# A change to a kernel

A Trainium2 kernel in Tile for eight cores. Each change is traced through the code before it is run; then its result is given, and at the end why.

## The inputs

From the reference program:

~~~python
kernel_name = 'mk_adj_preln_d1_adj_r2_3937d6'
_drawn_inputs = setup_float32
def setup_float32(seed: int=0):
    np.random.seed(seed)
    _w = jnp.asarray
    def _rec_inputs():
        import jax
        import jax.numpy as jnp
        _gk = jax.random.key(0)
        x = 7.22e-05 + 1 * jax.random.normal(jax.random.fold_in(_gk, 1), (8, 2048, 128), jnp.float32)
        _a = jax.random.bernoulli(jax.random.fold_in(_gk, 2), 0.000976562, (2048, 2048))
        _a = jnp.logical_or(_a, jnp.swapaxes(_a, -1, -2))
        _a = jnp.logical_or(_a, jnp.eye(2048, dtype=bool))
        _af = _a.astype(jnp.float32)
        _af = _af * jax.random.uniform(jax.random.fold_in(_gk, 3), (2048, 2048), jnp.float32, 0.05, 0.119748)
        adj = _af
        return (x, adj)
    x, adj = _rec_inputs()
    def _L0_gnn_setup():
        import jax, jax.numpy as jnp
        import numpy as np
        B, N, F_IN, F_OUT = (8, 2048, 128, 128)
        key = jax.random.key(0)
        k1, k2, k3 = jax.random.split(key, 3)
        H = jax.random.normal(k1, (B, N, F_IN), dtype=jnp.float32)
        W = jax.random.normal(k2, (F_IN, F_OUT), dtype=jnp.float32) * (1.0 / np.sqrt(F_IN))
        A = jax.random.normal(k3, (N, N), dtype=jnp.float32) * (1.414 * np.sqrt(2.0 / (N + N)))
        return {'H': H, 'W': W, 'A': A}
    _L0_gnn_all = _L0_gnn_setup()
    _L0_gnn_in = {k: v for k, v in _L0_gnn_all.items() if k in ('W',)}
    del _L0_gnn_all
    return {'x': x, 'adj': adj, 'L0_gnn_W': _L0_gnn_in['W']}
def setup_float32(seed=0):
    import zlib
    import numpy as np
    out = dict(_drawn_inputs(seed))
    spreads = {}
    factors = {}
    for name, (base, spread) in spreads.items():
        noise = np.random.default_rng([zlib.crc32(name.encode()), seed]).standard_normal(out[name].shape)
        drawn = base * np.exp(spread * noise) if base else spread * noise
        out[name] = jnp.asarray(drawn.astype(out[name].dtype))
    for name, factor in factors.items():
        out[name] = (out[name] * factor).astype(out[name].dtype)
    return out
def setup_inputs():
    return {k: jnp.asarray(v).astype(jnp.bfloat16) for k, v in setup_float32(0).items()}
~~~

## The kernel

This version passes the check below.

~~~python
from concourse import bass, mybir
from concourse.libnrt import ArmIdentity, get_dma_mask_from_physical
from concourse.masks import make_identity
F32 = mybir.dt.float32
BF = mybir.dt.bfloat16
ALU = mybir.AluOpType
ACT = mybir.ActivationFunctionType
AX = mybir.AxisListType
ET = mybir.EngineType
B, N, F = 8, 2048, 128
NR = 8
NB = N // NR
T = 16
EPS = 1e-5
N_ARMS = 512
WARM1 = 20
WARM2 = 12
TINY = 2e-35
def input_shard_spec():
    return {"x": (None, ("core_a", "core_b", "hbm"), None)}
def _chip_of(arm):
    base = arm.logical - arm.logical % 8
    chip = {}
    for k in range(N_ARMS):
        a = ArmIdentity(k, n=N_ARMS)
        if base <= a.logical < base + 8 and a.node_id_4 == arm.node_id_4:
            chip[a.logical - base] = a.pa
    assert len(chip) == 8 and all(p.rid == arm.pa.rid for p in chip.values())
    return chip
def _plan():
    plan = {}
    for k in range(N_ARMS):
        arm = ArmIdentity(k, n=N_ARMS)
        chip = _chip_of(arm)
        masks = {r: get_dma_mask_from_physical(chip[r].phys, chip[0].phys) for r in range(1, NR)}
        plan[arm.logical, arm.node_id_4] = (arm.logical % 8, chip[0], masks)
    return plan
PLAN = _plan()
def kernel(tc, ins, outs):
    nc = tc.nc
    x, adj, W = ins["x"], ins["adj"], ins["L0_gnn_W"]
    out = outs[0]
    from contextlib import ExitStack
    with ExitStack() as st:
        pool = st.enter_context(tc.sbuf_pool(name="sb", bufs=1))
        psa = st.enter_context(tc.psum_pool(name="psa", bufs=6))
        psb = st.enter_context(tc.psum_pool(name="psb", bufs=2))
        tmpp = st.enter_context(tc.sbuf_pool(name="tmpp", bufs=3))
        def bank():
            return psa.tile([128, 512], F32, name="bank")
        def side():
            return psb.tile([128, 512], F32, name="side")
        H = [pool.tile([128, T, F], BF, name=f"H{b}") for b in range(B)]
        G = [pool.tile([128, NR, 2 * F], BF, name=f"G{b}") for b in range(B - 1)]
        O = [pool.tile([128, 2 * F], BF, name=f"O{b}") for b in range(B - 1)]
        G7 = [tc.dram_tile([NR, 128, F], BF, name=f"G7{h}") for h in range(2)]
        O7 = [pool.tile([128, F], BF, name=f"O7{h}") for h in range(2)]
        PA = pool.tile([128, NR, T], F32, name="PA")
        tcc = st.enter_context(
            tc.collective(
                replica_groups=[list(range(8))],
                shared_outs=[h[:] for h in H] + [g[:] for g in G] + [g[:, :, :] for g in G7] + [PA[:]],
                sems=20,
            )
        )
        sem_d, sem_lh, sem_lo = tcc.sems[17:20]
        xs = pool.tile([128, B, 2, F], BF, name="xs")
        xf = xs[:].rearrange("p b j f -> p b (j f)")
        xv = x[:, :, :].rearrange("b (p j) f -> p b (j f)", j=2)
        for k in range(2):
            nc.scalar.dma_start(out=xf[:, 2 * k : 2 * k + 2, :], in_=xv[:, 2 * k : 2 * k + 2, :])
        w = pool.tile([F, F], BF, name="w")
        nc.scalar.dma_start(out=w[:], in_=W[:, :])
        p_sp = nc.sync.partition_id()
        p_dve = nc.vector.partition_id()
        acol = pool.tile([128, T, NB], BF, name="acol")
        arow = [pool.tile([128, N], BF, name=f"arow{i}") for i in range(2)]
        acol_src = adj[:, bass.ds(p_sp * NB, NB)].rearrange("(p t) n -> p t n", t=T)
        for i in range(2):
            nc.sync.dma_start(out=arow[i][:], in_=adj[bass.ds(p_sp * NB + 128 * i, 128), :])
        CUTS = tuple(range(0, T + 2, 2))
        for lo, hi in zip(CUTS, CUTS[1:]):
            nc.sync.dma_start(out=acol[:, lo:hi, :], in_=acol_src[:, lo:hi, :])
        nc.sync.dma_start(out=xf[:, 4:8, :], in_=xv[:, 4:8, :])
        st.enter_context(tc.manual_schedule(engines={ET.DVE, ET.PE, ET.Activation, ET.Pool}))
        ident = pool.tile([128, 128], BF, name="ident")
        make_identity(nc, ident[:])
        junk = pool.tile([128, 256], BF, name="junk")
        nc.vector.memset(junk[:], 0.0)
        def warm(n, ps):
            for _ in range(n):
                nc.tensor.matmul(ps[:, 0:NB], junk[:, 0:128], junk[:], start=True, stop=True)
        epst = pool.tile([128, 1], F32, name="epst")
        nc.vector.memset(epst[:], EPS)
        tiny = pool.tile([128, 1], F32, name="tiny")
        nc.vector.memset(tiny[:], TINY)
        dummy = pool.tile([128, 1], F32, name="dummy")
        nc.scalar.activation(out=dummy[:], in_=epst[:], func=ACT.Sqrt)
        sel = pool.tile([128, NB], BF, name="sel")
        nc.vector.tensor_copy(
            out=sel[:].rearrange("k (q t) -> k q t", t=T),
            in_=ident[:, bass.ds(p_dve * 16, 16)].unsqueeze(2).to_broadcast([128, 16, T]),
        )
        neg = pool.tile([128, 8], F32, name="neg")
        nc.vector.tensor_reduce(
            out=neg[:], in_=ident[:].rearrange("p (q e) -> p e q", e=8), axis=AX.X, op=ALU.add, negate=True
        )
        neg7 = pool.tile([128, T], F32, name="neg7")
        nc.vector.tensor_reduce(
            out=neg7[:], in_=ident[:].rearrange("p (q t) -> p t q", t=T), axis=AX.X, op=ALU.add, negate=True
        )
        x7 = pool.tile([128, 2, F], BF, name="x7")
        hw7 = pool.tile([128, 2, F], BF, name="hw7")
        warm(WARM1, side())
        stt = pool.tile([128, 2 * B, 6], F32, name="stats")
        small = {n: pool.tile([128, 2 * B], F32, name=n) for n in ("mean", "df", "v4", "rs")}
        c = pool.tile([128, B, 2, F], BF, name="c")
        cT = pool.tile([128, B, NB], BF, name="cT")
        hw = pool.tile([128, B, 2, F], BF, name="hw")
        def stats(b, j):
            nc.vector.bn_stats(out=stt[:, 2 * b + j, :], in_=xs[:, b, j, :])
        def moments(b, stage):
            mean, df, v4, _ = [small[n][:, 2 * b : 2 * b + 4] for n in ("mean", "df", "v4", "rs")]
            q = stt[:, 2 * b : 2 * b + 4, :]
            if stage == 0:
                nc.vector.tensor_tensor(out=df, in0=q[:, :, 1], in1=q[:, :, 4], op=ALU.subtract)
                nc.vector.tensor_tensor(out=v4, in0=q[:, :, 2], in1=q[:, :, 5], op=ALU.add)
                nc.vector.tensor_tensor(out=mean, in0=q[:, :, 1], in1=q[:, :, 4], op=ALU.add)
            elif stage == 1:
                nc.vector.tensor_tensor(out=df, in0=df, in1=df, op=ALU.mult)
                nc.vector.tensor_scalar(out=mean, in0=mean, scalar1=-0.5, scalar2=None, op0=ALU.mult)
            else:
                nc.vector.scalar_tensor_tensor(out=v4, in0=v4, scalar=4.0 / F, in1=df, op0=ALU.mult, op1=ALU.add)
        def deviation(b):
            v4 = small["v4"][:, 2 * b : 2 * b + 4]
            nc.scalar.activation(out=v4, in_=v4, func=ACT.Sqrt, bias=epst[:], scale=0.25)
        def inverse(b):
            nc.vector.reciprocal(out=small["rs"][:, 2 * b : 2 * b + 4], in_=small["v4"][:, 2 * b : 2 * b + 4])
        def normalize(b, j, eng):
            k = 2 * b + j
            eng.tensor_scalar(
                out=c[:, b, j, :], in0=xs[:, b, j, :], scalar1=small["mean"][:, k : k + 1],
                scalar2=small["rs"][:, k : k + 1], op0=ALU.add, op1=ALU.mult,
            )
        def center(b, j):
            k = 2 * b + j
            nc.vector.tensor_scalar(
                out=c[:, b, j, :], in0=xs[:, b, j, :], scalar1=small["mean"][:, k : k + 1], scalar2=0.0,
                op0=ALU.add, op1=ALU.max,
            )
        def flip(b0):
            ps = side()
            for k in range(4):
                nc.tensor.matmul(
                    ps[:, 128 * k : 128 * k + 128], c[:, b0 + k // 2, k % 2, :], ident[:], start=True, stop=True
                )
            return ps
        def rectify(b, ps, k):
            nc.scalar.activation(
                out=cT[:, b, :].rearrange("f (p j) -> f j p", j=2),
                in_=ps[:, NB * k : NB * k + NB].rearrange("f (j p) -> f j p", j=2), func=ACT.Relu,
            )
        def own(b, j):
            return cT[:, b, :].rearrange("f (p j) -> f j p", j=2)[:, j, :]
        def times_w(b, ps, k):
            for j in range(2):
                o = NB * k + 128 * j
                nc.tensor.matmul(ps[:, o : o + 128], own(b, j), w[:], start=True, stop=True)
        def scale_hw(b0, ps):
            for k in range(4):
                b, j = b0 + k // 2, k % 2
                rs = small["rs"][:, 2 * b + j : 2 * b + j + 1]
                src = ps[k // 2][:, 128 * j : 128 * j + 128]
                if k < 2:
                    nc.scalar.activation(out=hw[:, b, j, :], in_=src, func=ACT.Copy, scale=rs)
                else:
                    nc.vector.tensor_scalar(out=hw[:, b, j, :], in0=src, scalar1=rs, scalar2=None, op0=ALU.mult)
        def keep_hw(b, ps, k):
            nc.scalar.copy(out=hw[:, b, :, :], in_=ps[:, NB * k : NB * k + NB].rearrange("p (j f) -> p j f", j=2))
        def send_h(b):
            inc = tcc.remote_dma_broadcast_einops(
                H[b][:], hw[:, b, :, :], remote_sem=tcc.sems[b], local_sem=sem_lh,
                repeat="R (q e) j f -> S (R q) (e j) f", sizes={"e": 8, "j": 2},
            )
            tcc.wait_inc(tcc.sems[b], inc, acquire=[H[b][:]])
        S = pool.tile([128, T, NB], BF, name="S")
        P = pool.tile([128, T], F32, name="P")
        PAIRS = [(0, 2), (2, 4), (4, 6), (6, 8), (8, 10), (10, 12), (12, 13), (13, 14), (14, 15), (15, 16)]
        banks = {}
        def rows(i, g):
            lo, hi = PAIRS[g]
            if i == 0:
                banks[g] = side() if g in (6, 7) else bank()
            art = arow[i][:].rearrange("p (m t) -> p m t", t=T)
            for t in range(lo, hi):
                o = NB * (t - lo) + 128 * i
                nc.tensor.matmul(
                    banks[g][:, o : o + 128], art[:, :, t], ident[:], start=(i == 0 and t == lo), stop=False
                )
        def cols(g, act):
            lo, hi = PAIRS[g]
            ps = banks[g]
            nc.tensor.matmul(ps[:, 0 : NB * (hi - lo)], ident[:], acol[:, lo:hi, :], start=False, stop=True)
            for t in range(lo, hi):
                src = ps[:, NB * (t - lo) : NB * (t - lo) + NB]
                if act:
                    nc.scalar.activation(out=S[:, t, :], in_=src, func=ACT.Relu, accum_out=P[:, t : t + 1])
                else:
                    nc.vector.tensor_scalar(
                        out=S[:, t, :], in0=src, scalar1=0.0, scalar2=0.0, op0=ALU.max, op1=ALU.add,
                        accum_out=P[:, t : t + 1],
                    )
        for b, j in ((0, 0), (0, 1), (1, 0), (1, 1)):
            stats(b, j)
        moments(0, 0)
        stats(2, 0)
        moments(0, 1)
        moments(0, 2)
        deviation(0)
        for b in (0, 1):
            for j in range(2):
                center(b, j)
        inverse(0)
        stats(2, 1)
        stats(3, 0)
        stats(3, 1)
        f0 = flip(0)
        rectify(0, f0, 0)
        rectify(1, f0, 1)
        for g in range(4):
            rows(0, g)
        g01 = [side(), side()]
        for b in range(2):
            times_w(b, g01[b], 0)
        for k in range(3):
            moments(2, k)
        scale_hw(0, g01)
        deviation(2)
        inverse(2)
        for b in (2, 3):
            for j in range(2):
                normalize(b, j, nc.gpsimd)
        send_h(0)
        for g in range(4, 6):
            rows(0, g)
        for g in range(3):
            rows(1, g)
        cols(0, False)
        rows(1, 3)
        cols(1, True)
        for g in range(4, 6):
            rows(1, g)
        cols(2, False)
        for i in range(2):
            rows(i, 6)
        cols(3, True)
        for i in range(2):
            rows(i, 7)
        cols(4, False)
        cols(5, True)
        for i in range(2):
            rows(i, 8)
        cols(6, False)
        cols(7, False)
        for i in range(2):
            rows(i, 9)
        cols(8, True)
        cols(9, False)
        f2 = flip(2)
        rectify(2, f2, 0)
        rectify(3, f2, 1)
        g2 = side()
        spare = bank()
        warm(3, spare)
        times_w(2, g2, 0)
        warm(1, spare)
        times_w(3, g2, 1)
        keep_hw(2, g2, 0)
        keep_hw(3, g2, 1)
        pinc = tcc.remote_dma_broadcast_einops(
            PA[:], P[:], remote_sem=sem_d, local_sem=sem_lh, repeat="R p t -> S p R t",
        )
        tcc.wait_inc(sem_d, pinc, acquire=[PA[:]])
        send_h(1)
        send_h(2)
        send_h(3)
        for b, j in ((4, 0), (4, 1), (5, 0), (5, 1)):
            stats(b, j)
        moments(4, 0)
        warm(WARM2, spare)
        dsum = pool.tile([128, T], F32, name="dsum")
        dl = pool.tile([128, T], F32, name="dl")
        nc.vector.tensor_reduce(out=dsum[:], in_=PA[:].rearrange("p r t -> p t r"), axis=AX.X, op=ALU.add)
        nc.scalar.activation(out=dsum[:], in_=dsum[:], func=ACT.Sqrt, bias=tiny[:])
        moments(4, 1)
        moments(4, 2)
        stats(6, 0)
        for lo, hi in ((0, 3), (3, T)):
            nc.vector.reciprocal(out=dl[:, lo:hi], in_=dsum[:, lo:hi])
        deviation(4)
        y = {}
        def product(b, j, t):
            if t == 0:
                y[b, j] = bank()
            nc.tensor.matmul(
                y[b, j][:, 0:F], L[t][:].rearrange("k (p j) -> k j p", j=2)[:, j, :], H[b][:, t, :],
                start=(t == 0), stop=(t == T - 1),
            )
        nd = pool.tile([128, 2], F32, name="nd")
        nd7 = pool.tile([128, 2], F32, name="nd7")
        dd = pool.tile([128, 2, T], BF, name="dd")
        def split_degrees():
            nc.vector.tensor_copy(out=dd[:, 0, :], in_=dl[:])
            nc.vector.tensor_tensor(out=dd[:, 1, :], in0=dl[:], in1=dd[:, 0, :], op=ALU.subtract)
        def own_degrees():
            ps = bank()
            rhs = dd[:].rearrange("k a t -> k (a t)")
            nc.tensor.matmul(
                ps[:, 0 : 2 * T], sel[:].rearrange("k (p j) -> k j p", j=2)[:, 0, :], rhs, start=True, stop=True
            )
            for h in range(2):
                o = 2 * T * (h + 1)
                nc.tensor.matmul(
                    ps[:, o : o + 2 * T], sel[:, 128 * h : 128 * h + 128], rhs, start=True, stop=True
                )
            pick = pool.tile([128, 2, 2, 8], F32, name="pick")
            pick7 = pool.tile([128, 2, 2, T], F32, name="pick7")
            for a in range(2):
                nc.vector.tensor_tensor(
                    out=pick[:, :, a, :], in0=ps[:, T * a : T * a + T].rearrange("p (e j) -> p j e", j=2),
                    in1=neg[:].unsqueeze(1).to_broadcast([128, 2, 8]), op=ALU.mult,
                )
            nc.vector.tensor_reduce(out=nd[:], in_=pick[:].rearrange("p j a e -> p j (a e)"), axis=AX.X, op=ALU.add)
            nc.vector.tensor_tensor(
                out=pick7[:].rearrange("p h a t -> p (h a) t"),
                in0=ps[:, 2 * T : 6 * T].rearrange("p (h t) -> p h t", t=T),
                in1=neg7[:].unsqueeze(1).to_broadcast([128, 4, T]), op=ALU.mult,
            )
            nc.vector.tensor_reduce(out=nd7[:], in_=pick7[:].rearrange("p h a t -> p h (a t)"), axis=AX.X, op=ALU.add)
        def last_hw():
            ps = side()
            for h in range(2):
                nc.tensor.matmul(
                    ps[:, F * h : F * h + F], cT[:, B - 1, 128 * h : 128 * h + 128], w[:], start=True, stop=True
                )
            nc.scalar.copy(out=hw7[:], in_=ps[:, 0 : 2 * F].rearrange("p (h f) -> p h f", h=2))
        outv = out[:, :, :].rearrange("b (r p j) f -> b p r (j f)", r=NR, j=2)
        tmps = {}
        def post(b, j):
            if b not in tmps:
                tmps[b] = tmpp.tile([128, 2, F], F32, name="tmp")
            nc.vector.scalar_tensor_tensor(
                out=tmps[b][:, j, :], in0=y[b, j][:, 0:F], scalar=nd[:, j : j + 1], in1=hw[:, b, j, :],
                op0=ALU.mult, op1=ALU.add,
            )
        def close(b, js):
            lo, hi = js
            nc.vector.scalar_tensor_tensor(
                out=O[b][:, F * lo : F * hi], in0=tmps[b][:, lo:hi, :].rearrange("p j f -> p (j f)"), scalar=0.0,
                in1=xf[:, b, F * lo : F * hi], op0=ALU.max, op1=ALU.add,
            )
        def keep(b):
            nc.scalar.dma_start(out=outv[b, :, 0, :], in_=O[b][:])
        def gather(b):
            sem = tcc.sems[B + b]
            for arm in tc.SwitchCoreId([ET.Pool, ET.SP], n=N_ARMS):
                rank, root, masks = PLAN[arm.logical, arm.node_id_4]
                if rank == 0:
                    tcc.wait_inc(sem, sum(m.bit_count() for m in masks.values()), acquire=[G[b][:]])
                    nc.sync.dma_start(out=outv[b, :, 1:, :], in_=G[b][:, 1:, :])
                else:
                    tcc.remote_dma(
                        G[b][:, rank, :], O[b][:], remote_sem=sem, local_sem=sem_lo,
                        pid=root.pnc, routing_id=root.rid, dma_engine_mask=masks[rank],
                    )
        out7 = out[B - 1].rearrange("(r h m) f -> r h m f", r=NR, h=2)
        outg = out[B - 1].rearrange("(r h m) f -> h r (m f)", r=NR, h=2)
        def half(h):
            yh = bank()
            for t in range(T):
                nc.tensor.matmul(
                    yh[:, 0:F], L[t][:, 128 * h : 128 * h + 128],
                    H[B - 1][:, t, :], start=(t == 0), stop=(t == T - 1),
                )
            return yh
        def finish_half(h, yh):
            tmp = tmpp.tile([128, F], F32, name="tmp7")
            nc.vector.scalar_tensor_tensor(
                out=tmp[:], in0=yh[:, 0:F], scalar=nd7[:, h : h + 1], in1=hw7[:, h, :], op0=ALU.mult, op1=ALU.add,
            )
            nc.vector.scalar_tensor_tensor(
                out=O7[h][:], in0=tmp[:], scalar=0.0, in1=x7[:, h, :], op0=ALU.max, op1=ALU.add,
            )
        def keep_half(h):
            nc.scalar.dma_start(out=out7[0, h], in_=O7[h][:])
        def gather_half(h):
            sem = tcc.sems[2 * B - 1 + h]
            for arm in tc.SwitchCoreId([ET.Pool, ET.SP], n=N_ARMS):
                rank, root, masks = PLAN[arm.logical, arm.node_id_4]
                if rank == 0:
                    tcc.wait_inc(sem, sum(m.bit_count() for m in masks.values()), acquire=[G7[h][:, :, :]])
                    nc.sync.dma_start(out=outg[h, 1:, :], in_=G7[h][1:, :, :].rearrange("r m f -> r (m f)"))
                else:
                    tcc.remote_dma(
                        G7[h][rank, :, :], O7[h][:], remote_sem=sem, local_sem=sem_lo,
                        pid=root.pnc, routing_id=root.rid, dma_engine_mask=masks[rank],
                    )
                    if h == 1:
                        tcc.wait_inc(
                            sem_lo, (B + 1) * masks[rank].bit_count(),
                            acquire_for_writing=[o[:] for o in O + O7], block_collective=True,
                        )
        def finish(b):
            post(b, 0)
            post(b, 1)
            close(b, (0, 2))
        def batch(b):
            for t in range(T):
                for j in range(2):
                    product(b, j, t)
        L = [pool.tile([128, NB], BF, name=f"L{t}") for t in range(T)]
        for t in range(T):
            if t in (3, 6, 9, 12, 15):
                nc.scalar.activation(out=L[t][:], in_=S[:, t, :], func=ACT.Copy, scale=dl[:, t : t + 1])
            else:
                nc.vector.tensor_scalar(
                    out=L[t][:], in0=S[:, t, :], scalar1=dl[:, t : t + 1], scalar2=None, op0=ALU.mult
                )
            for j in range(2):
                product(0, j, t)
            if t == 0:
                inverse(4)
                for b in (4, 5):
                    for j in range(2):
                        normalize(b, j, nc.gpsimd)
            if t == 14:
                f4 = flip(4)
        g4 = side()
        for b in (4, 5):
            rectify(b, f4, b - 4)
        nc.scalar.dma_start(out=x7[:], in_=x[B - 1].rearrange("(h m) f -> m h f", h=2))
        split_degrees()
        stats(6, 1)
        stats(7, 0)
        stats(7, 1)
        for k in range(3):
            moments(6, k)
        for t in range(T):
            if t == 1:
                times_w(4, g4, 0)
                keep_hw(4, g4, 0)
                send_h(4)
            if t == 3:
                times_w(5, g4, 1)
                keep_hw(5, g4, 1)
                deviation(6)
                send_h(5)
            if t == 4:
                own_degrees()
                inverse(6)
                for j in range(2):
                    normalize(6, j, nc.vector)
                    normalize(7, j, nc.gpsimd)
            if t == 14:
                f6 = flip(6)
                g6 = side()
                for b in (6, 7):
                    rectify(b, f6, b - 6)
            for j in range(2):
                product(1, j, t)
        finish(0)
        gather(0)
        for t in range(T):
            if t == 4:
                for b in (6, 7):
                    times_w(b, g6, b - 6)
                    keep_hw(b, g6, b - 6)
                last_hw()
            for j in range(2):
                product(2, j, t)
        finish(1)
        keep(0)
        keep(1)
        gather(1)
        send_h(6)
        send_h(7)
        batch(3)
        finish(2)
        keep(2)
        gather(2)
        for b in range(4, B - 1):
            batch(b)
            finish(b - 1)
            keep(b - 1)
            gather(b - 1)
        y7 = half(0)
        finish(B - 2)
        keep(B - 2)
        gather(B - 2)
        finish_half(0, y7)
        keep_half(0)
        gather_half(0)
        y7 = half(1)
        finish_half(1, y7)
        keep_half(1)
        tcc.wait_inc(
            sem_lh, 9 * nc.gpsimd.remote_dma_broadcast_local_sem_inc,
            acquire_for_writing=[hw[:], P[:]], block_collective=True,
        )
        gather_half(1)
~~~

## The check

Each version is built for the chip and then run in the instruction-level simulator with its race detector on. The run must end, and the outputs must be finite and agree with the reference within bounds. A version can fail by a data race, a semaphore race, a deadlock, NaN or inf, wrong values, a read of memory that it has not written, or a refusal by the build. The simulator fills memory that was never written with NaN and refuses most reads of bytes that still belong to an earlier tile. Tile gives a tile its slot at its first write; tiles of one tag take their slots in the order in which the code first writes them, while other ready work may be reordered; a deadlock over slots is found when the kernel is built.

## Change 1, to the kernel above

~~~diff
--- before.py
+++ after.py
@@ -236,16 +236,16 @@
             moments(2, k)
         scale_hw(0, g01)
         deviation(2)
+        for g in range(4, 6):
+            rows(0, g)
+        for g in range(3):
+            rows(1, g)
+        cols(0, False)
         inverse(2)
         for b in (2, 3):
             for j in range(2):
                 normalize(b, j, nc.gpsimd)
         send_h(0)
-        for g in range(4, 6):
-            rows(0, g)
-        for g in range(3):
-            rows(1, g)
-        cols(0, False)
         rows(1, 3)
         cols(1, True)
         for g in range(4, 6):
@@ -435,6 +435,7 @@
                         normalize(b, j, nc.gpsimd)
             if t == 14:
                 f4 = flip(4)
+        deviation(6)
         g4 = side()
         for b in (4, 5):
             rectify(b, f4, b - 4)
@@ -446,32 +447,31 @@
         for k in range(3):
             moments(6, k)
         for t in range(T):
-            if t == 1:
-                times_w(4, g4, 0)
-                keep_hw(4, g4, 0)
-                send_h(4)
-            if t == 3:
-                times_w(5, g4, 1)
-                keep_hw(5, g4, 1)
-                deviation(6)
-                send_h(5)
-            if t == 4:
+            if t == 2:
                 own_degrees()
                 inverse(6)
                 for j in range(2):
                     normalize(6, j, nc.vector)
                     normalize(7, j, nc.gpsimd)
-            if t == 14:
-                f6 = flip(6)
-                g6 = side()
-                for b in (6, 7):
-                    rectify(b, f6, b - 6)
+            if t == 4:
+                times_w(4, g4, 0)
+                keep_hw(4, g4, 0)
+                send_h(4)
+            if t == 5:
+                times_w(5, g4, 1)
+                keep_hw(5, g4, 1)
+                send_h(5)
             for j in range(2):
                 product(1, j, t)
         finish(0)
         gather(0)
         for t in range(T):
-            if t == 4:
+            if t == 0:
+                f6 = flip(6)
+                g6 = side()
+                for b in (6, 7):
+                    rectify(b, f6, b - 6)
+            if t == 7:
                 for b in (6, 7):
                     times_w(b, g6, b - 6)
                     keep_hw(b, g6, b - 6)
~~~

### Trace

1. The diff, in order.
 - Hunk 1: `rows(0, 4..5)`, `rows(1, 0..2)` and `cols(0, False)` move ahead of `inverse(2)`, the four Pool `normalize` calls and `send_h(0)`. This touches tag `bank`, `S`, `P`, `small["rs"]`, `c` and H0.
 - Hunk 2: `deviation(6)` is inserted after the batch-0 product loop, before `g4 = side()`. This touches `v4[:, 12:16]`.
 - Hunk 3, batch-1 loop: `own_degrees`, `inverse(6)` and the normalizations go from t=4 to t=2. `times_w`/`keep_hw`/`send_h` for 4 and 5 go to t=4 and t=5. The old `deviation(6)` is removed.
 - Hunk 3, batch-2 loop: `flip(6)`, `g6 = side()` and the rectifications arrive at t=0. The use of g6 moves from t=4 to t=7.

2. Hunk 1: can the moved matmuls starve the `bank` slots? Groups 0..3 hold four slots and groups 4 and 5 take the other two, so six of six. `rows(1, 0..2)` only add to held banks, and `cols(0)` finishes bank 0. The order of first writes in `bank` is unchanged. DVE now evacuates bank 0 before `inverse(2)`. The PE work behind that evacuation needs arow, acol and ident, none of which depends on `inverse(2)` or `send_h(0)`. No cycle forms.

3. Hunk 1: is c[2..3] ready for `flip(2)`? `normalize` on Pool reads rs[4:8], which `inverse(2)` writes after `deviation(2)`. `flip(2)` still comes after `cols(9)`. The order closes.

4. Hunk 3, batch-2 loop: do the `side` slots still turn over? The order of first writes is f4, g4, f6, g6, then last_hw. f6 takes the slot of f4, freed by the two `rectify` calls. g6 takes that of g4, freed by `keep_hw(5)` at t=5 of batch 1. Both releases are traced earlier and do not need f6. At t=7 g6 is written by `times_w`, and last_hw takes the slot of f6 after `rectify(7)`. It closes.

5. Hunk 3: does `own_degrees` at t=2 have its inputs and a bank? `split_degrees()` is traced before the loop and fills dd. y[0,*], y[1,*] and this ps make five banks of six. y[2,*] can take the sixth and then the slot freed by the `pick` reads. cT[4..5] are rectified before the loop, so t=4 and t=5 are fed.

6. Hunk 2: who writes v4[:, 12:16] before `deviation(6)`? The call runs `nc.scalar.activation(out=v4, in_=v4, func=ACT.Sqrt, bias=epst[:], scale=0.25)` with b=6, so columns 12 to 15. The only writers of those columns are `moments(6, 0)` and `moments(6, 2)`. Both sit in `for k in range(3): moments(6, k)`, which follows `stats(6, 1)`, `stats(7, 0)` and `stats(7, 1)`, all after the new line. Earlier moments calls have b=0, 2 and 4, covering columns 0:4, 4:8 and 8:12. `tensor_reduce`, `reciprocal` and the rest do not touch v4.

7. Could the engines still run moments first? DVE and Activation are under `manual_schedule`, and dependencies follow trace order. The activation is traced first, so `moments(6, 0)` is held behind it as a later write of the same bytes. The read therefore always meets unwritten SBUF. `small["v4"]` is a tile of its own in a pool with `bufs=1`, already owned since `moments(0, 0)`, so these are not another tile's bytes. They hold the NaN fill.

8. What follows? By the Trainium skill's ScalarE page, ACTIVATE computes func(scale * in + bias); 0.25·NaN + 1e-5 is NaN, and Sqrt writes NaN to v4[12:16]. Later `moments(6, 0)` overwrites with finite sums and `moments(6, 2)` gives four times the variance. `inverse(6)` then takes the reciprocal with no square root, near 0.25 instead of 1. So NaN exists on the way, and batches 6 and 7 would be finite but wrongly scaled afterwards.

9. Weighing: the reordering of matmuls, slots and sends closes. The read of v4[12:16] before its writer is certain on every schedule and comes first. It shows as NaN at the Sqrt activation; if that passed unnoticed, wrong values in batches 6 and 7 would follow. The forecast is a failure through NaN on the way, with an unwritten read as its cause.

Verdict before the run: it produces NaN or inf (chance of passing: 2 in 100).

### Result

The version read memory that it had not written, or went out of bounds.

~~~text
concourse.bass_interp.WorkerFailure: Worker process crashed during simulation: 1 (exit code 1), 3 (exit code 1), 4 (exit code 1), 5 (exit code 1), 6 (exit code 1), 7 (exit code 1), 8 (exit code 1)
Worker 1 raised RuntimeError: Attempt to read data for sbuf tensor v4_208 (id: 49) accessed memory that's uninitialized
(The other workers' errors are in this exception's `raised`, and on stderr.)
~~~

## Trying a fix

Steps 6 and 7 found this fault: `v4_208` is `small["v4"]`, read unwritten in columns 12 to 15 by the moved `deviation(6)`. The repair must place that call after the `moments(6, k)` loop and before `inverse(6)`; directly after the loop keeps it outside the products.

~~~diff
--- before.py
+++ after.py
@@ -436,5 +436,4 @@
             if t == 14:
                 f4 = flip(4)
-        deviation(6)
         g4 = side()
         for b in (4, 5):
@@ -447,4 +446,5 @@
         for k in range(3):
             moments(6, k)
+        deviation(6)
         for t in range(T):
             if t == 2:
~~~

The square root now reads v4[:, 12:16] after `moments(6, 2)` and writes it before `inverse(6)` at t=2, so both values are defined and scaled correctly. Activation waits there for DVE, whose statistics need only the loaded x. The slot orders of `side` and `bank` and the order of sends are untouched by the patch. A second fault hidden in the other moved lines is the remaining risk, and it looks small. Chance of passing: 93 in 100.

The patched version passed the check.

The run confirms that the square root now reads written columns and that the rest of the change passes with it; the patched version was not run on a chip. The patch cures the fault. It gives up only the early place of `deviation(6)`, ahead of the rectifications of batches 4 and 5, and still places it earlier in the code than the starting kernel did. The top of the `if t == 2:` branch, before `inverse(6)`, would also have served. No hunk was tested alone.

## Why change 1 failed

The deciding rule is that in the simulator most reads, this activation's among them, need an earlier write of the same bytes through the same tile; it comes from the message and the check's text. Before the change the call stood at t == 3 of the batch-1 loop, after the moments of batch 6, and that place protected its read.

A chip would be harmed too, by the code (not run): batches 6 and 7 would be scaled with no square root taken, as step 8 works out.

The trace in hindsight. Steps 6 and 7 decided it, and the cause is the real one. The manifestation was misplaced: step 9's "shows as NaN at the Sqrt activation" is false, because the simulator refused the read itself. Step 8's "Sqrt writes NaN to v4[12:16]" and "So NaN exists on the way" and the verdict's "it produces NaN or inf" are false for the same reason: the run stopped at the read. Step 6's "The only writers of those columns are `moments(6, 0)` and `moments(6, 2)`" leaves out the in-place activation of `deviation(6)`, which writes `out=v4`: there are three writers. Step 6's "`reciprocal` and the rest do not touch v4" is false as well: `inverse` reads `small["v4"]`. Neither slip alters the finding. Step 8's wrong values in batches 6 and 7 were not run. The patched version passed, which settles the slot and order doubts of steps 2 to 5 for the simulator.

To carry over. When an instruction that reads a tile is moved earlier, check that the writes of the very bytes it reads are still traced before it, since an earlier write to other columns of the same tile does not serve.
